# A change to a kernel

A Trainium2 kernel in Tile for eight cores. Each change is traced through the code before it is run; then its result is given, and at the end why.

## The inputs

From the reference program:

~~~python
kernel_name = 'mk_adj_resnorm_d2_adj_1024_38a92d'
def setup_float32(seed: int = 0):
    np.random.seed(seed)
    _w = jnp.asarray
    def _rec_inputs():
        import jax
        import jax.numpy as jnp
        _gk = jax.random.key(0)
        x = -0.0003929 + 0.9999 * jax.random.normal(jax.random.fold_in(_gk, 1), (32, 512, 1024), jnp.float32)
        _w = (1.0 + jnp.arange(512, dtype=jnp.float32)) ** -0.5
        _w = _w / _w.mean()
        _pij = jnp.clip(0.0625 * _w[:, None] * _w[None, :], 0.0, 1.0)
        _a = jax.random.uniform(jax.random.fold_in(_gk, 2), (512, 512)) < _pij
        _a = jnp.logical_or(_a, jnp.swapaxes(_a, -1, -2))
        _a = jnp.logical_or(_a, jnp.eye(512, dtype=bool))
        _af = _a.astype(jnp.float32)
        _af = _af * jax.random.uniform(jax.random.fold_in(_gk, 3), (512, 512), jnp.float32, 0.05, 0.198159)
        adj = _af
        return x, adj
    x, adj = _rec_inputs()
    def _L0_gnn_setup():
        import jax, jax.numpy as jnp
        import numpy as np
        NEG_SLOPE = 0.01
        key = jax.random.key(0)
        k1, k2, k3, k4, k5 = jax.random.split(key, 5)
        B, C, N, O = (32, 512, 1024, 512)
        x = jax.random.normal(k1, (B, C, N), dtype=jnp.float32)
        wq = jax.random.normal(k2, (C,), dtype=jnp.float32) * (1.0 / np.sqrt(C))
        wk = jax.random.normal(k3, (C,), dtype=jnp.float32) * (1.0 / np.sqrt(C))
        wm = jax.random.normal(k4, (O, C), dtype=jnp.float32) * (1.0 / np.sqrt(C))
        bm = jax.random.normal(k5, (O,), dtype=jnp.float32) * 0.01
        return {'x': x, 'wq': wq, 'wk': wk, 'wm': wm, 'bm': bm}
    _L0_gnn_all = _L0_gnn_setup()
    _L0_gnn_in = {k: v for k, v in _L0_gnn_all.items() if k in ('wq', 'wk', 'bm', )}
    del _L0_gnn_all
    def _L1_gnn_setup():
        import jax, jax.numpy as jnp
        import numpy as np
        DIM = 199
        K_HOP = 3
        def _khop_support(n, k):
            A = np.eye(n, dtype=np.float64)
            idx = np.arange(n)
            A[idx, (idx + 1) % n] = 1.0
            A[(idx + 1) % n, idx] = 1.0
            S = np.linalg.matrix_power(A, k)
            return (S > 0).astype(np.float32)
        key = jax.random.key(0)
        kx, kk = jax.random.split(key)
        batch, n, f = (256, DIM, 1024)
        x = jax.random.normal(kx, (batch, n, f), dtype=jnp.float32)
        support = jnp.asarray(_khop_support(n, K_HOP))
        limit = float(np.sqrt(6.0 / (n + n)))
        kernel = jax.random.uniform(kk, (n, n), minval=-limit, maxval=limit, dtype=jnp.float32)
        bias = jnp.zeros((f,), dtype=jnp.float32)
        return {'x': x, 'support': support, 'kernel': kernel, 'bias': bias}
    _L1_gnn_all = _L1_gnn_setup()
    _L1_gnn_in = {k: v for k, v in _L1_gnn_all.items() if k in ('bias', )}
    del _L1_gnn_all
    return {
        "x": x,
        "adj": adj,
        "L0_gnn_wq": _L0_gnn_in["wq"],
        "L0_gnn_wk": _L0_gnn_in["wk"],
        "L0_gnn_bm": _L0_gnn_in["bm"],
        "L1_gnn_bias": _L1_gnn_in["bias"],
    }
def setup_inputs():
    return {k: jnp.asarray(v).astype(jnp.bfloat16) for k, v in setup_float32(0).items()}
~~~

## The kernel

This version passes the check below.

~~~python
import contextlib
import concourse.bass as bass
import concourse.tile as tile
from concourse import mybir
from concourse.libnrt import (
    PhysicalAddress,
    get_dma_mask_from_physical,
    logical_to_physical_core_id,
)
from concourse.masks import make_identity
BF = mybir.dt.bfloat16
F32 = mybir.dt.float32
ALU = mybir.AluOpType
ACTF = mybir.ActivationFunctionType
AX = mybir.AxisListType
ET = mybir.EngineType
P = 128
NB = 4
C = 512
N = 1024
CT = C // P
NT = N // P
S = 3
EPS = 1e-5
SLOPE = 0.01
def input_shard_spec():
    return {"x": (("core_a", "core_b", "hbm"), None, None)}
def kernel(tc, ins, outs):
    nc = tc.nc
    x, adj = ins["x"], ins["adj"]
    wq, wk, bm, bias = ins["L0_gnn_wq"], ins["L0_gnn_wk"], ins["L0_gnn_bm"], ins["L1_gnn_bias"]
    out = outs[0]
    with (
        tc.tile_pool(name="const", bufs=1) as const,
        tc.tile_pool(name="xp", bufs=1) as xp,
        tc.tile_pool(name="wk", bufs=2) as wp,
        tc.tile_pool(name="one", bufs=1) as op,
        tc.tile_pool(name="small", bufs=4) as sp,
        tc.tile_pool(name="psb", bufs=3, space=bass.MemoryType.PSUM) as psb,
        tc.tile_pool(name="psy", bufs=2, space=bass.MemoryType.PSUM) as psy,
        tc.tile_pool(name="rx", bufs=1) as rx,
        contextlib.ExitStack() as stack,
    ):
        slots = [rx.tile([P, 7, N], BF, name=f"slot{i}") for i in range(S)]
        cc = stack.enter_context(
            tc.collective(replica_groups=[list(range(8))], shared_outs=[t[:] for t in slots], sems=2 * S)
        )
        arrived, freed = cc.sems[:S], cc.sems[S:]
        nc.scalar.preload_act_table_set("natural_log_exp_and_others")
        xs = [xp.tile([P, CT, N], BF, name=f"x{b}") for b in range(NB)]
        adj_sb = const.tile([P, CT, C], BF, name="adj_sb")
        rows = const.tile([12, P], BF, name="rows")
        bias_bf = const.tile([P, N], BF, name="bias_bf")
        nc.sync.dma_start(out=adj_sb[:], in_=adj[:, :].rearrange("(t p) m -> p t m", p=P))
        nc.scalar.dma_start(out=rows[0:4, :], in_=wq[:].rearrange("(t p) -> t p", p=P))
        nc.scalar.dma_start(out=rows[4:8, :], in_=wk[:].rearrange("(t p) -> t p", p=P))
        nc.scalar.dma_start(out=rows[8:12, :], in_=bm[:].rearrange("(t p) -> t p", p=P))
        for b in range(NB):
            nc.sync.dma_start(out=xs[b][:], in_=x[b].rearrange("(t p) n -> p t n", p=P))
        nc.scalar.dma_start(out=bias_bf[:], in_=bias[:].partition_broadcast(P))
        epst = const.tile([P, 1], F32, name="epst")
        nc.vector.memset(epst[:], EPS)
        ident = const.tile([P, P], BF, name="ident")
        make_identity(nc, ident[:])
        wmT = const.tile([P, CT, C], BF, name="wmT")
        for t in range(CT):
            pt = psy.tile([P, C], BF, name="pt", tag="y")
            for o in range(CT):
                nc.tensor.transpose(pt[:, o * P:(o + 1) * P], adj_sb[:, o, t * P:(t + 1) * P], ident[:])
            nc.vector.tensor_copy(wmT[:, t, :], pt[:])
        vt = psy.tile([P, 12], BF, name="vt", tag="y")
        nc.tensor.transpose(vt[:], rows[:], ident[0:12, 0:12])
        wqk = const.tile([P, CT, 2], BF, name="wqk")
        nc.vector.tensor_copy(wqk[:].rearrange("p t j -> p j t"), vt[:, 0:8].rearrange("p (j t) -> p j t", j=2))
        nbm = const.tile([P, CT], F32, name="nbm")
        nc.vector.tensor_scalar(nbm[:], vt[:, 8:12], -1.0, None, ALU.mult)
        w2 = const.tile([P, CT, C], BF, name="w2")
        for t in range(CT):
            nc.vector.tensor_tensor(w2[:, t, :], adj_sb[:, t, :], adj_sb[:, t, :], ALU.mult)
            blk = w2[:, t, t * P:(t + 1) * P]
            nc.vector.tensor_tensor(blk, blk, ident[:], ALU.add)
        ys, wts, dinv, x1s, zst = {}, {}, {}, {}, {}
        def y_stage(b, nts):
            if b not in ys:
                ys[b] = (
                    wp.tile([P, NT, C], BF, name="y"),
                    psy.tile([P, NT, 2], F32, name="qk", tag="qk", bufs=1) if False else None,
                )
            yt = ys[b][0]
            for j in nts:
                py = psy.tile([P, C], F32, name="py", tag="y")
                for t in range(CT):
                    nc.tensor.matmul(py[:], lhsT=xs[b][:, t, j * P:(j + 1) * P], rhs=wmT[:, t, :],
                                     start=(t == 0), stop=(t == CT - 1))
                nc.scalar.activation(yt[:, j, :], py[:], ACTF.Copy, scale=bcol[b][:, j:j + 1])
        bcol, acol, abrow = {}, {}, {}
        def qk_stage(b):
            pq = psy.tile([P, NT, 2], F32, name="pq", tag="y")
            for j in range(NT):
                for t in range(CT):
                    nc.tensor.matmul(pq[:, j, :], lhsT=xs[b][:, t, j * P:(j + 1) * P], rhs=wqk[:, t, :],
                                     start=(t == 0), stop=(t == CT - 1))
            qk = sp.tile([P, NT, 2], F32, name="qk")
            nc.vector.tensor_copy(qk[:], pq[:])
            q, k = qk[:, :, 0], qk[:, :, 1]
            qm = sp.tile([P, 1], BF, name="qm")
            nc.vector.reduce_max(qm[:], q, AX.X)
            pm = psy.tile([P, P], F32, name="pm", tag="y")
            nc.tensor.matmul(pm[:], lhsT=qm[:, 0:1].to_broadcast([P, P]), rhs=ident[:], start=True, stop=True)
            qmax = sp.tile([P, 1], F32, name="qmax")
            nc.vector.reduce_max(qmax[:], pm[:], AX.X)
            s = sp.tile([P, NT], F32, name="s")
            nc.vector.tensor_scalar(s[:], q, qmax[:, 0:1], None, ALU.subtract)
            tp = sp.tile([P, 2, NT], F32, name="tp")
            nc.vector.tensor_scalar(tp[:, 0, :], k, qmax[:, 0:1], 0.0, ALU.add, ALU.min)
            nc.vector.tensor_scalar(tp[:, 1, :], k, qmax[:, 0:1], 0.0, ALU.add, ALU.max)
            ac = sp.tile([P, NT], F32, name="ac")
            bc = sp.tile([P, NT], F32, name="bc")
            nc.scalar.activation(ac[:], s[:], ACTF.Exp, scale=1.0 - SLOPE)
            nc.scalar.activation(bc[:], s[:], ACTF.Exp, scale=SLOPE)
            ab = sp.tile([P, 2, NT], BF, name="ab")
            nc.scalar.activation(ab[:, 0, :], tp[:, 0, :], ACTF.Exp, scale=1.0 - SLOPE)
            nc.scalar.activation(ab[:, 1, :], tp[:, 1, :], ACTF.Exp, scale=-(1.0 - SLOPE))
            bcb = sp.tile([P, NT], BF, name="bcb")
            nc.vector.tensor_copy(bcb[:], bc[:])
            AB = wp.tile([P, 2, N], BF, name="AB")
            for h in range(2):
                pb = psb.tile([P, N], F32, name="pb", tag="big")
                for j in range(NT):
                    nc.tensor.matmul(pb[:, j * P:(j + 1) * P], lhsT=ab[:, h, j:j + 1].to_broadcast([P, P]),
                                     rhs=ident[:], start=True, stop=True)
                nc.scalar.copy(AB[:, h, :], pb[:])
            bcol[b], acol[b], abrow[b] = bc, ac, (AB, bcb)
        def w_stage(b):
            AB, _ = abrow[b]
            wt = wp.tile([P, NT, N], BF, name="wt")
            for j in range(NT):
                nc.vector.tensor_scalar(wt[:, j, :], AB[:, 0, :], acol[b][:, j:j + 1], None, ALU.mult)
                nc.vector.tensor_tensor(wt[:, j, :], wt[:, j, :], AB[:, 1, :], ALU.max)
            wts[b] = wt
        ones32 = const.tile([P, P], BF, name="ones32")
        nc.vector.memset(ones32[:], 1.0 / 32.0)
        def d_stage(b):
            _, bcb = abrow[b]
            pd = psb.tile([P, N], F32, name="pd", tag="big")
            for h in range(2):
                for j in range(NT):
                    g = 32 * (j % 4)
                    nc.tensor.matmul(pd[g:g + 32, h * 512:(h + 1) * 512], lhsT=bcb[:, j:j + 1].to_broadcast([P, 32]),
                                     rhs=wts[b][:, j, h * 512:(h + 1) * 512], start=(j < 4), stop=(j >= 4),
                                     tile_position=(0, g))
            db = op.tile([P, N], BF, name="db")
            nc.scalar.copy(db[:], pd[:])
            pe = psb.tile([P, N], F32, name="pe", tag="big")
            for h in range(2):
                nc.tensor.matmul(pe[:, h * 512:(h + 1) * 512], lhsT=ones32[:], rhs=db[:, h * 512:(h + 1) * 512],
                                 start=True, stop=True)
            di = wp.tile([P, N], F32, name="di")
            nc.scalar.activation(di[:], pe[:], ACTF.Ln)
            nc.scalar.activation(di[:], di[:], ACTF.Exp, scale=-1.0)
            dinv[b] = di
        def ln_tail(src, sm, dst, on_act):
            nm = sp.tile([P, 1], F32, name="nm")
            nc.vector.tensor_scalar(nm[:], sm[:], -1.0 / N, None, ALU.mult)
            junk = wp.tile([P, N], BF, name="junk")
            sq = sp.tile([P, 1], F32, name="sq")
            nc.scalar.activation(junk[:], src, ACTF.Square, bias=nm[:, 0:1], accum_out=sq[:])
            rs = sp.tile([P, 1], F32, name="rs")
            nc.scalar.activation(rs[:], sq[:], ACTF.Ln, scale=1.0 / N, bias=epst[:, 0:1])
            nc.scalar.activation(rs[:], rs[:], ACTF.Exp, scale=-0.5)
            if on_act:
                nb = sp.tile([P, 1], F32, name="nb")
                nc.vector.tensor_tensor(nb[:], nm[:], rs[:], ALU.mult)
                nc.scalar.activation(dst, src, ACTF.Identity, bias=nb[:, 0:1], scale=rs[:, 0:1])
            else:
                nc.vector.tensor_scalar(dst, src, nm[:, 0:1], rs[:, 0:1], ALU.add, ALU.mult)
        def agg_stage(b, t):
            pa = psb.tile([P, N], F32, name="pa", tag="big")
            for h in range(2):
                for j in range(NT):
                    nc.tensor.matmul(pa[:, h * 512:(h + 1) * 512], lhsT=ys[b][0][:, j, t * P:(t + 1) * P],
                                     rhs=wts[b][:, j, h * 512:(h + 1) * 512], start=(j == 0), stop=(j == NT - 1))
            z = wp.tile([P, N], F32, name="z")
            nc.vector.tensor_tensor(z[:], pa[:], dinv[b][:], ALU.mult)
            zs = sp.tile([P, 1], F32, name="zs")
            nc.vector.scalar_tensor_tensor(z[:], z[:], nbm[:, t:t + 1], xs[b][:, t, :], ALU.max, ALU.add,
                                           accum_out=zs[:])
            if b not in x1s:
                x1s[b] = wp.tile([P, CT, N], BF, name="x1")
            ln_tail(z[:], zs, x1s[b][:, t, :], True)
        def out_stage(b, t):
            po = psb.tile([P, N], F32, name="po", tag="big")
            for h in range(2):
                for j in range(CT):
                    nc.tensor.matmul(po[:, h * 512:(h + 1) * 512], lhsT=w2[:, j, t * P:(t + 1) * P],
                                     rhs=x1s[b][:, j, h * 512:(h + 1) * 512], start=(j == 0), stop=(j == CT - 1))
            u = wp.tile([P, N], F32, name="u")
            us = sp.tile([P, 1], F32, name="us")
            nc.vector.scalar_tensor_tensor(u[:], po[:], 1.0, bias_bf[:], ALU.mult, ALU.add, accum_out=us[:])
            ln_tail(u[:], us, xs[b][:, t, :], False)
        order = contextlib.ExitStack()
        order.enter_context(tc.manual_schedule(engines={ET.PE}))
        qk_stage(0)
        w_stage(0)
        y_stage(0, range(NT))
        for b in range(NB):
            if b + 1 < NB:
                qk_stage(b + 1)
            d_stage(b)
            for t in range(CT):
                agg_stage(b, t)
                if b >= 1:
                    out_stage(b - 1, t)
                if b + 1 < NB:
                    y_stage(b + 1, range(2 * t, 2 * t + 2))
                if t == 0 and b + 1 < NB:
                    w_stage(b + 1)
        for t in range(CT):
            out_stage(NB - 1, t)
        order.close()
        K = NB * CT
        ov = out.rearrange("(r b) c n -> b c r n", b=NB)
        order2 = contextlib.ExitStack()
        order2.enter_context(tc.manual_schedule(engines={ET.SP, ET.Pool}))
        for arm in tc.SwitchCoreId([ET.Pool, ET.SP], n=256):
            rank = arm.logical % 8
            base = arm.logical - rank
            peers = [
                PhysicalAddress.from_phys(logical_to_physical_core_id(base + r, arm.node_id_4), node_id=arm.node_id_4)
                for r in range(8)
            ]
            if rank:
                dst = peers[0]
                mask = get_dma_mask_from_physical(arm.pa.phys, dst.phys)
                for k in range(K):
                    b, t = divmod(k, CT)
                    s = k % S
                    if k >= S:
                        cc.wait_inc(freed[s], 2, block_collective=True)
                    cc.remote_dma(slots[s][:, rank - 1, :], xs[b][:, t, :], remote_sem=arrived[s],
                                  pid=dst.pnc, routing_id=dst.rid, dma_engine_mask=mask)
            else:
                total = sum(get_dma_mask_from_physical(p.phys, arm.pa.phys).bit_count() for p in peers[1:])
                cc.wait_entry_barrier(synchronizes=[t[:] for t in slots])
                for k in range(K):
                    b, t = divmod(k, CT)
                    s = k % S
                    rows_ = slice(t * P, (t + 1) * P)
                    nc.sync.dma_start(out=ov[b, rows_, 0, :], in_=xs[b][:, t, :])
                    cc.wait_inc(arrived[s], total, acquire=[slots[s][:]])
                    nc.sync.dma_start(out=ov[b, rows_, 1:8, :], in_=slots[s][:])
                    if k + S < K:
                        cc.remote_sem_update_broadcast(freed[s], release=[slots[s][:]])
                for s in range(S):
                    cc.wait_inc(freed[s], 2 * len(range(s, K - S, S)), block_collective=True)
        order2.close()
~~~

## The check

Each version is built for the chip and then run in the instruction-level simulator with its race detector on. The run must end, and the outputs must be finite and agree with the reference within bounds. A version can fail by a data race, a semaphore race, a deadlock, NaN or inf, wrong values, a read of memory that it has not written, or a refusal by the build. The simulator fills memory that was never written with NaN and refuses most reads of bytes that still belong to an earlier tile. Tile gives a tile its slot at its first write; tiles of one tag take their slots in the order in which the code first writes them, while other ready work may be reordered; a deadlock over slots is found when the kernel is built.

## Change 1, to the kernel above

~~~diff
--- before.py
+++ after.py
@@ -46,55 +46,75 @@
             tc.collective(replica_groups=[list(range(8))], shared_outs=[t[:] for t in slots], sems=2 * S)
         )
         arrived, freed = cc.sems[:S], cc.sems[S:]
-        nc.scalar.preload_act_table_set("natural_log_exp_and_others")
         xs = [xp.tile([P, CT, N], BF, name=f"x{b}") for b in range(NB)]
         adj_sb = const.tile([P, CT, C], BF, name="adj_sb")
         rows = const.tile([12, P], BF, name="rows")
         bias_bf = const.tile([P, N], BF, name="bias_bf")
-        nc.sync.dma_start(out=adj_sb[:], in_=adj[:, :].rearrange("(t p) m -> p t m", p=P))
         nc.scalar.dma_start(out=rows[0:4, :], in_=wq[:].rearrange("(t p) -> t p", p=P))
         nc.scalar.dma_start(out=rows[4:8, :], in_=wk[:].rearrange("(t p) -> t p", p=P))
+        nc.sync.dma_start(out=adj_sb[:], in_=adj[:, :].rearrange("(t p) m -> p t m", p=P))
+        for h in range(2):
+            cols = slice(h * 512, (h + 1) * 512)
+            nc.sync.dma_start(out=xs[0][:, :, cols], in_=x[0].rearrange("(t p) n -> p t n", p=P)[:, :, cols])
         nc.scalar.dma_start(out=rows[8:12, :], in_=bm[:].rearrange("(t p) -> t p", p=P))
-        for b in range(NB):
+        for b in range(1, NB):
             nc.sync.dma_start(out=xs[b][:], in_=x[b].rearrange("(t p) n -> p t n", p=P))
-        nc.scalar.dma_start(out=bias_bf[:], in_=bias[:].partition_broadcast(P))
+        nc.sync.dma_start(out=bias_bf[:], in_=bias[:].partition_broadcast(P))
+        nc.scalar.preload_act_table_set("natural_log_exp_and_others")
+        warm = const.tile([P, 512], BF, name="warm")
+        nc.vector.memset(warm[:], 0.0)
         epst = const.tile([P, 1], F32, name="epst")
         nc.vector.memset(epst[:], EPS)
+        ones32 = const.tile([P, P], BF, name="ones32")
+        nc.vector.memset(ones32[:], 1.0 / 32.0)
         ident = const.tile([P, P], BF, name="ident")
         make_identity(nc, ident[:])
-        wmT = const.tile([P, CT, C], BF, name="wmT")
-        for t in range(CT):
-            pt = psy.tile([P, C], BF, name="pt", tag="y")
-            for o in range(CT):
-                nc.tensor.transpose(pt[:, o * P:(o + 1) * P], adj_sb[:, o, t * P:(t + 1) * P], ident[:])
-            nc.vector.tensor_copy(wmT[:, t, :], pt[:])
+        order = contextlib.ExitStack()
+        order.enter_context(tc.manual_schedule(engines={ET.PE}))
+        pw = psb.tile([P, N], F32, name="pw", tag="big")
+        for i in range(8):
+            nc.tensor.matmul(pw[:, (i % 2) * 512:(i % 2 + 1) * 512], lhsT=warm[:, 0:P], rhs=warm[:],
+                             start=True, stop=True)
         vt = psy.tile([P, 12], BF, name="vt", tag="y")
-        nc.tensor.transpose(vt[:], rows[:], ident[0:12, 0:12])
+        nc.tensor.transpose(vt[:, 0:8], rows[0:8, :], ident[0:8, 0:8])
         wqk = const.tile([P, CT, 2], BF, name="wqk")
         nc.vector.tensor_copy(wqk[:].rearrange("p t j -> p j t"), vt[:, 0:8].rearrange("p (j t) -> p j t", j=2))
+        wmT = const.tile([P, CT, C], BF, name="wmT")
+        pts = [psb.tile([P, 2, C], BF, name="pt", tag="big") for _ in range(2)]
+        for t in range(CT):
+            for o in range(CT):
+                nc.tensor.transpose(pts[t // 2][:, t % 2, o * P:(o + 1) * P], adj_sb[:, o, t * P:(t + 1) * P],
+                                    ident[:])
+        nc.vector.tensor_copy(wmT[:, 0:2, :], pts[0][:])
+        nc.scalar.copy(wmT[:, 2:4, :], pts[1][:])
         nbm = const.tile([P, CT], F32, name="nbm")
-        nc.vector.tensor_scalar(nbm[:], vt[:, 8:12], -1.0, None, ALU.mult)
         w2 = const.tile([P, CT, C], BF, name="w2")
-        for t in range(CT):
-            nc.vector.tensor_tensor(w2[:, t, :], adj_sb[:, t, :], adj_sb[:, t, :], ALU.mult)
-            blk = w2[:, t, t * P:(t + 1) * P]
-            nc.vector.tensor_tensor(blk, blk, ident[:], ALU.add)
-        ys, wts, dinv, x1s, zst = {}, {}, {}, {}, {}
-        def y_stage(b, nts):
+        def late_weights():
+            vb = psy.tile([P, 12], BF, name="vb", tag="y")
+            nc.tensor.transpose(vb[:], rows[:], ident[0:12, 0:12])
+            nc.vector.tensor_scalar(nbm[:], vb[:, 8:12], -1.0, None, ALU.mult)
+            for t in range(CT):
+                nc.vector.tensor_tensor(w2[:, t, :], adj_sb[:, t, :], adj_sb[:, t, :], ALU.mult)
+                blk = w2[:, t, t * P:(t + 1) * P]
+                nc.vector.tensor_tensor(blk, blk, ident[:], ALU.add)
+        ys, wts, dinv, x1s, pqs, qks = {}, {}, {}, {}, {}, {}
+        bcol, acol, abcol, abrow, pds = {}, {}, {}, {}, {}
+        late = []
+        def y_stage(b, js, wide=False):
             if b not in ys:
-                ys[b] = (
-                    wp.tile([P, NT, C], BF, name="y"),
-                    psy.tile([P, NT, 2], F32, name="qk", tag="qk", bufs=1) if False else None,
-                )
-            yt = ys[b][0]
-            for j in nts:
-                py = psy.tile([P, C], F32, name="py", tag="y")
+                ys[b] = wp.tile([P, NT, C], BF, name="y")
+            if wide:
+                big = psb.tile([P, N], F32, name="pyw", tag="big")
+            for i, j in enumerate(js):
+                py = big[:, i * C:(i + 1) * C] if wide else psy.tile([P, C], F32, name="py", tag="y")[:]
                 for t in range(CT):
-                    nc.tensor.matmul(py[:], lhsT=xs[b][:, t, j * P:(j + 1) * P], rhs=wmT[:, t, :],
+                    nc.tensor.matmul(py, lhsT=xs[b][:, t, j * P:(j + 1) * P], rhs=wmT[:, t, :],
                                      start=(t == 0), stop=(t == CT - 1))
-                nc.scalar.activation(yt[:, j, :], py[:], ACTF.Copy, scale=bcol[b][:, j:j + 1])
-        bcol, acol, abrow = {}, {}, {}
-        def qk_stage(b):
+                if wide:
+                    late.append((j, py))
+                else:
+                    nc.scalar.activation(ys[b][:, j, :], py, ACTF.Copy, scale=bcol[b][:, j:j + 1])
+        def qk_mm(b):
             pq = psy.tile([P, NT, 2], F32, name="pq", tag="y")
             for j in range(NT):
                 for t in range(CT):
@@ -102,9 +122,14 @@
                                      start=(t == 0), stop=(t == CT - 1))
             qk = sp.tile([P, NT, 2], F32, name="qk")
             nc.vector.tensor_copy(qk[:], pq[:])
+            qm = sp.tile([P, 1], BF, name="qm")
+            nc.vector.reduce_max(qm[:], qk[:, :, 0], AX.X)
+            qks[b] = (qk, qm)
+            bcol[b] = sp.tile([P, NT], F32, name="bc")
+            acol[b] = sp.tile([P, NT], F32, name="ac")
+        def qk_max(b):
+            qk, qm = qks[b]
             q, k = qk[:, :, 0], qk[:, :, 1]
-            qm = sp.tile([P, 1], BF, name="qm")
-            nc.vector.reduce_max(qm[:], q, AX.X)
             pm = psy.tile([P, P], F32, name="pm", tag="y")
             nc.tensor.matmul(pm[:], lhsT=qm[:, 0:1].to_broadcast([P, P]), rhs=ident[:], start=True, stop=True)
             qmax = sp.tile([P, 1], F32, name="qmax")
@@ -114,34 +139,32 @@
             tp = sp.tile([P, 2, NT], F32, name="tp")
             nc.vector.tensor_scalar(tp[:, 0, :], k, qmax[:, 0:1], 0.0, ALU.add, ALU.min)
             nc.vector.tensor_scalar(tp[:, 1, :], k, qmax[:, 0:1], 0.0, ALU.add, ALU.max)
-            ac = sp.tile([P, NT], F32, name="ac")
-            bc = sp.tile([P, NT], F32, name="bc")
-            nc.scalar.activation(ac[:], s[:], ACTF.Exp, scale=1.0 - SLOPE)
-            nc.scalar.activation(bc[:], s[:], ACTF.Exp, scale=SLOPE)
             ab = sp.tile([P, 2, NT], BF, name="ab")
             nc.scalar.activation(ab[:, 0, :], tp[:, 0, :], ACTF.Exp, scale=1.0 - SLOPE)
             nc.scalar.activation(ab[:, 1, :], tp[:, 1, :], ACTF.Exp, scale=-(1.0 - SLOPE))
+            nc.scalar.activation(bcol[b][:], s[:], ACTF.Exp, scale=SLOPE)
+            nc.scalar.activation(acol[b][:], s[:], ACTF.Exp, scale=1.0 - SLOPE)
             bcb = sp.tile([P, NT], BF, name="bcb")
-            nc.vector.tensor_copy(bcb[:], bc[:])
+            nc.vector.tensor_copy(bcb[:], bcol[b][:])
+            abcol[b] = (ab, bcb)
+        def ab_rows(b):
             AB = wp.tile([P, 2, N], BF, name="AB")
             for h in range(2):
                 pb = psb.tile([P, N], F32, name="pb", tag="big")
                 for j in range(NT):
-                    nc.tensor.matmul(pb[:, j * P:(j + 1) * P], lhsT=ab[:, h, j:j + 1].to_broadcast([P, P]),
+                    nc.tensor.matmul(pb[:, j * P:(j + 1) * P], lhsT=abcol[b][0][:, h, j:j + 1].to_broadcast([P, P]),
                                      rhs=ident[:], start=True, stop=True)
                 nc.scalar.copy(AB[:, h, :], pb[:])
-            bcol[b], acol[b], abrow[b] = bc, ac, (AB, bcb)
+            abrow[b] = AB
         def w_stage(b):
-            AB, _ = abrow[b]
+            AB = abrow[b]
             wt = wp.tile([P, NT, N], BF, name="wt")
             for j in range(NT):
                 nc.vector.tensor_scalar(wt[:, j, :], AB[:, 0, :], acol[b][:, j:j + 1], None, ALU.mult)
                 nc.vector.tensor_tensor(wt[:, j, :], wt[:, j, :], AB[:, 1, :], ALU.max)
             wts[b] = wt
-        ones32 = const.tile([P, P], BF, name="ones32")
-        nc.vector.memset(ones32[:], 1.0 / 32.0)
-        def d_stage(b):
-            _, bcb = abrow[b]
+        def d_sum(b):
+            bcb = abcol[b][1]
             pd = psb.tile([P, N], F32, name="pd", tag="big")
             for h in range(2):
                 for j in range(NT):
@@ -151,9 +174,11 @@
                                      tile_position=(0, g))
             db = op.tile([P, N], BF, name="db")
             nc.scalar.copy(db[:], pd[:])
+            pds[b] = db
+        def d_inv(b):
             pe = psb.tile([P, N], F32, name="pe", tag="big")
             for h in range(2):
-                nc.tensor.matmul(pe[:, h * 512:(h + 1) * 512], lhsT=ones32[:], rhs=db[:, h * 512:(h + 1) * 512],
+                nc.tensor.matmul(pe[:, h * 512:(h + 1) * 512], lhsT=ones32[:], rhs=pds[b][:, h * 512:(h + 1) * 512],
                                  start=True, stop=True)
             di = wp.tile([P, N], F32, name="di")
             nc.scalar.activation(di[:], pe[:], ACTF.Ln)
@@ -174,12 +199,15 @@
                 nc.scalar.activation(dst, src, ACTF.Identity, bias=nb[:, 0:1], scale=rs[:, 0:1])
             else:
                 nc.vector.tensor_scalar(dst, src, nm[:, 0:1], rs[:, 0:1], ALU.add, ALU.mult)
-        def agg_stage(b, t):
-            pa = psb.tile([P, N], F32, name="pa", tag="big")
-            for h in range(2):
-                for j in range(NT):
-                    nc.tensor.matmul(pa[:, h * 512:(h + 1) * 512], lhsT=ys[b][0][:, j, t * P:(t + 1) * P],
-                                     rhs=wts[b][:, j, h * 512:(h + 1) * 512], start=(j == 0), stop=(j == NT - 1))
+        def agg_mm(b, ts):
+            pas = {t: psb.tile([P, N], F32, name="pa", tag="big") for t in ts}
+            for j in range(NT):
+                for t in ts:
+                    for h in range(2):
+                        nc.tensor.matmul(pas[t][:, h * 512:(h + 1) * 512], lhsT=ys[b][:, j, t * P:(t + 1) * P],
+                                         rhs=wts[b][:, j, h * 512:(h + 1) * 512], start=(j == 0), stop=(j == NT - 1))
+            return pas
+        def agg_ln(b, t, pa):
             z = wp.tile([P, N], F32, name="z")
             nc.vector.tensor_tensor(z[:], pa[:], dinv[b][:], ALU.mult)
             zs = sp.tile([P, 1], F32, name="zs")
@@ -188,35 +216,72 @@
             if b not in x1s:
                 x1s[b] = wp.tile([P, CT, N], BF, name="x1")
             ln_tail(z[:], zs, x1s[b][:, t, :], True)
-        def out_stage(b, t):
-            po = psb.tile([P, N], F32, name="po", tag="big")
-            for h in range(2):
-                for j in range(CT):
-                    nc.tensor.matmul(po[:, h * 512:(h + 1) * 512], lhsT=w2[:, j, t * P:(t + 1) * P],
-                                     rhs=x1s[b][:, j, h * 512:(h + 1) * 512], start=(j == 0), stop=(j == CT - 1))
-            u = wp.tile([P, N], F32, name="u")
-            us = sp.tile([P, 1], F32, name="us")
-            nc.vector.scalar_tensor_tensor(u[:], po[:], 1.0, bias_bf[:], ALU.mult, ALU.add, accum_out=us[:])
-            ln_tail(u[:], us, xs[b][:, t, :], False)
-        order = contextlib.ExitStack()
-        order.enter_context(tc.manual_schedule(engines={ET.PE}))
-        qk_stage(0)
+        def agg_stage(b, t):
+            agg_ln(b, t, agg_mm(b, [t])[t])
+        def out_stage(b, ts):
+            pos = {t: psb.tile([P, N], F32, name="po", tag="big") for t in ts}
+            for js in (range(CT - 1), [CT - 1]):
+                for t in ts:
+                    for j in js:
+                        for h in range(2):
+                            nc.tensor.matmul(pos[t][:, h * 512:(h + 1) * 512], lhsT=w2[:, j, t * P:(t + 1) * P],
+                                             rhs=x1s[b][:, j, h * 512:(h + 1) * 512],
+                                             start=(j == 0), stop=(j == CT - 1))
+            for t in ts:
+                u = wp.tile([P, N], F32, name="u")
+                us = sp.tile([P, 1], F32, name="us")
+                nc.vector.scalar_tensor_tensor(u[:], pos[t][:], 1.0, bias_bf[:], ALU.mult, ALU.add, accum_out=us[:])
+                ln_tail(u[:], us, xs[b][:, t, :], False)
+        qk_mm(0)
+        y_stage(0, [0, 1], wide=True)
+        qk_max(0)
+        y_stage(0, [2, 3], wide=True)
+        for j, py in late:
+            nc.scalar.activation(ys[0][:, j, :], py, ACTF.Copy, scale=bcol[0][:, j:j + 1])
+        ab_rows(0)
         w_stage(0)
-        y_stage(0, range(NT))
-        for b in range(NB):
-            if b + 1 < NB:
-                qk_stage(b + 1)
-            d_stage(b)
-            for t in range(CT):
-                agg_stage(b, t)
-                if b >= 1:
-                    out_stage(b - 1, t)
-                if b + 1 < NB:
-                    y_stage(b + 1, range(2 * t, 2 * t + 2))
-                if t == 0 and b + 1 < NB:
-                    w_stage(b + 1)
-        for t in range(CT):
-            out_stage(NB - 1, t)
+        y_stage(0, range(4, NT))
+        pas = agg_mm(0, [0, 1])
+        late_weights()
+        d_sum(0)
+        qk_mm(1)
+        d_inv(0)
+        for t in (0, 1):
+            agg_ln(0, t, pas[t])
+        qk_max(1)
+        agg_stage(0, 2)
+        ab_rows(1)
+        w_stage(1)
+        y_stage(1, range(0, 3))
+        agg_stage(0, 3)
+        y_stage(1, range(3, NT))
+        for b in range(1, NB):
+            more = b + 1 < NB
+            d_sum(b)
+            out_stage(b - 1, [0])
+            d_inv(b)
+            agg_stage(b, 0)
+            if more:
+                qk_mm(b + 1)
+            out_stage(b - 1, [1])
+            if more:
+                qk_max(b + 1)
+            agg_stage(b, 1)
+            if more:
+                ab_rows(b + 1)
+                w_stage(b + 1)
+            out_stage(b - 1, [2])
+            if more:
+                y_stage(b + 1, range(0, 2))
+            agg_stage(b, 2)
+            if more:
+                y_stage(b + 1, range(2, 4))
+            out_stage(b - 1, [3])
+            agg_stage(b, 3)
+            if more:
+                y_stage(b + 1, range(4, NT))
+        out_stage(NB - 1, [0, 1, 2])
+        out_stage(NB - 1, [3])
         order.close()
         K = NB * CT
         ov = out.rearrange("(r b) c n -> b c r n", b=NB)
~~~

### Trace

1. The hunks, in order.
 - Setup: the activation-table preload moves after the loads. x[0] loads in two column halves on SP, and the bias load moves from ACT to SP. `warm` [128,512] BF is new, and `ones32` moves up.
 - PE's manual schedule opens earlier. `pw` (tag "big") takes 8 matmuls. `vt` gets only columns 0:8. `wmT` is built through two `pts` tiles (tag "big"), one copied by DVE and one by ACT.
 - `late_weights` holds `vb` (tag "y"), `nbm` and `w2`.
 - `y_stage` gains a wide form (tag "big") with deferred activations in `late`.
 - `qk_stage` splits into `qk_mm`, `qk_max`, `ab_rows`. `d_stage` splits into `d_sum`, `d_inv`. `agg_stage` splits into `agg_mm`, `agg_ln`. `out_stage` takes a list of t.
 - The main sequence is reordered. The collective tail is untouched.

2. Loads. `xs[0][:, :, cols]` for h=0 and h=1 covers columns 0:512 and 512:1024, so all of xs[0] is written. `range(1, NB)` covers the other three. Destination and source are both [128,4,512]. `rows` gets partitions 0:4, 4:8, 8:12 as before. `bias_bf` is still written before any `out_stage`. The SP manual schedule begins only at `order2`, after these loads. This closes.

3. Warm matmuls. `nc.vector.memset(warm[:], 0.0)` writes all 512 columns before `lhsT=warm[:, 0:P], rhs=warm[:]`. Outputs alternate columns 0:512 and 512:1024 of a 4 KiB tile, one 2 KiB bank each, all with `start=True`. Nothing reads `pw`. Its slot is free after its last write, and the next user writes through the same in-order PE. `warm` adds 1 KiB of SBUF per partition. The large tiles come to about 32 KiB for xs, 16 for const, 100 for the "wk" pool, 2 for db and 42 for slots, some 192 KiB before a few KiB of small tiles. The Trainium skill's SBUF page gives about 208 KiB usable, so the margin exceeds 5 KiB.

4. `vt`. The transpose of `rows[0:8, :]` with `ident[0:8, 0:8]` gives [128,8] into `vt[:, 0:8]`. Are the unwritten columns 8:12 still read? The only reader of `vt` is `vt[:, 0:8].rearrange(...)`. `nbm` now reads `vb[:, 8:12]`, and `nc.tensor.transpose(vb[:], rows[:], ident[0:12, 0:12])` writes all 12 columns. Closed.

5. `pts`. Each is [128,2,512] BF = 2 KiB, one bank inside a two-bank "big" slot. t=0,1 write `pts[0]`; t=2,3 write `pts[1]`, with 128-column offsets at o·128. Each run of 128 bf16 elements is even and word-aligned, so the PSUM page's pairing rule for 2-byte transposes does no harm. DVE copies two planes to `wmT[:, 0:2, :]`, ACT two to `wmT[:, 2:4, :]`. Shapes agree, and all of `wmT` is written before the first `y_stage`. The tiles lie in different slots, so the DVE read of one and PE write of the other share no bank.

6. Wide `y_stage`. With js=[0,1], `py` is `big[:, 0:512]` then `big[:, 512:1024]`, one bank each, t from 0 to 3 with start at 0 and stop at 3. The second call uses js=[2,3] and a fresh `big`. `late` then holds j=0..3, and the loop writes `ys[0][:, j, :]` with `bcol[0]`. Is `bcol[0]` written by then? It is created in `qk_mm(0)` and written in `qk_max(0)`, which precedes the loop. `range(4, NT)` fills j=4..7. All eight planes exist before `agg_mm(0, [0, 1])`. In the narrow form, `big` is never evaluated.

7. Can "big" (three slots) lock up in the prologue? `pw`, `pts[0]` and `pts[1]` fill three. The first `pyw` takes the slot `pw` gave up; the second waits for a wmT copy. `pb` h=0 takes another, and `pb` h=1 needs a slot released by the h=0 copy or by late activations. The late activations need `bcol[0]`, whose chain runs through pq, pm (tag "y"), DVE and ACT. The PE work feeding it stands earlier in PE order. No cycle.

8. The tightest spot is `agg_mm(0,[0,1])`, which takes two slots. They are held until `agg_ln` multiplies by `dinv[0]`, which needs `d_inv(0)`. In between, `d_sum(0)` takes the third slot with `pd`, released by `nc.scalar.copy(db[:], pd[:])`, and `pe` needs a slot. If slots rotated strictly, counting from pw=0 puts pa at 1 and 2, pd at 0 and pe at 1, on a live `pa`, a cycle. Allocation, however, takes slots from a free pool, so `pe` takes the slot `pd` released. The db copy depends on pd alone. Then `di`, `z` and both `pa` releases follow. Closed, on that allocation rule.

9. "y" tag, two one-bank slots: vt, pq, pm, py×4, vb, pq(1), pm(1), py and so on. Each is written right after its tile call. Readers are DVE copies or an ACT activation whose `bcol[b]` was set by an earlier `qk_max(b)`. In the loop, `qk_max(b + 1)` stands before `y_stage(b + 1, range(0, 2))`. PSUM totals 3·2+2·1 = 8 banks, unchanged.

10. Accumulation interleaving. `agg_mm` for ts=[0,1] writes j=0 for t0h0, t0h1, t1h0, t1h1, then j=1. These are four open groups in four banks, and `start=(j == 0)` clears only its own bank. `out_stage` with [0,1,2] runs j=0..2 for each t, then j=3 for each t: six groups in six banks, start at j=0, stop at j=3. The zero-region rule of the PSUM page is kept. The third `po` can wait for `pa(3,3)`, whose release needs only `dinv[3]` and DVE. No cycle there.

11. Double-buffered SBUF tags.
 - `ys[2]` is first written at b=1 after `out_stage(0,[2])`, over ys[0], whose last reader `agg_stage(0,3)` came earlier on PE.
 - `wts[2]` replaces wts[0], read last by the same stage. `AB(2)` replaces AB(0), read by `w_stage(0)`.
 - `x1s[2]` is written at b=2 over x1s[0], read last by `out_stage(0,[3])` at b=1.
 - `di` at b reuses b-2.
 - `db` has one slot: db(1) follows `d_inv(0)`, and each `d_inv(b)` precedes `d_sum(b+1)`.
 - Three `u` tiles pass through two slots in write order, each freed by its own `ln_tail`.
 - `bc`, `ac`, `ab`, `bcb`, `qk` and `qm` have four slots for four batches.

12. Are inputs overwritten early? `out_stage(b-1, ...)` writes `xs[b-1]`. Its readers are qk_mm, y_stage and the residual read in `agg_ln(b-1, t)`. All four agg stages of b-1 precede the first out_stage of b-1. `x1s[b-1]` is likewise complete by then.

13. Late weights. `late_weights()` precedes the first `agg_ln`, which reads `nbm`, and every `out_stage`, which reads `w2`. `adj_sb` is never overwritten. The values of exp, w, d and y are computed by the same formulas; only order differs. `ones32` is written before `d_inv`. The loop indices cover every y plane (0:3 and 3:8 for b=1; 0:2, 2:4, 4:8 later) and out t=0..3 for b=0..3.

14. Collective tail. Slots, semaphores and counts are unchanged; it reads `xs[b][:, t, :]` after `ln_tail` has written it, under the same names.

15. Weighing. No unwritten read, shared bank or slot cycle was found. The riskiest new access is the `pe` tile while both `pa` tiles are live; it closes with `nc.scalar.copy(db[:], pd[:])` freeing the third slot. The remaining risk is a build-time slot deadlock. The forecast is that the version passes.

Verdict before the run: it passes the check (chance of passing: 88 in 100).

### Result

The version passed the check.

## Why change 1 passed

A near version read memory that it had not written, or went out of bounds:

~~~text
concourse.bass_interp.WorkerFailure: Worker process crashed during simulation: 1 (exit code 1), 2 (exit code 1), 3 (exit code 1), 4 (exit code 1), 5 (exit code 1), 6 (exit code 1), 7 (exit code 1), 8 (exit code 1)
Worker 1 raised RuntimeError: Attempt to read data for sbuf tensor bc_228 (id: 26) accessed memory that's uninitialized
(The other workers' errors are in this exception's `raised`, and on stderr.)
~~~

From that version to this one:

~~~diff
--- before.py
+++ after.py
@@ -100,4 +100,5 @@
         ys, wts, dinv, x1s, pqs, qks = {}, {}, {}, {}, {}, {}
         bcol, acol, abcol, abrow, pds = {}, {}, {}, {}, {}
+        late = []
         def y_stage(b, js, wide=False):
             if b not in ys:
@@ -110,5 +111,8 @@
                     nc.tensor.matmul(py, lhsT=xs[b][:, t, j * P:(j + 1) * P], rhs=wmT[:, t, :],
                                      start=(t == 0), stop=(t == CT - 1))
-                nc.scalar.activation(ys[b][:, j, :], py, ACTF.Copy, scale=bcol[b][:, j:j + 1])
+                if wide:
+                    late.append((j, py))
+                else:
+                    nc.scalar.activation(ys[b][:, j, :], py, ACTF.Copy, scale=bcol[b][:, j:j + 1])
         def qk_mm(b):
             pq = psy.tile([P, NT, 2], F32, name="pq", tag="y")
@@ -233,4 +237,6 @@
         qk_max(0)
         y_stage(0, [2, 3], wide=True)
+        for j, py in late:
+            nc.scalar.activation(ys[0][:, j, :], py, ACTF.Copy, scale=bcol[0][:, j:j + 1])
         ab_rows(0)
         w_stage(0)
~~~

The easiest place to break is the first wide call. `y_stage(0, [0, 1], wide=True)` is traced before `qk_max(0)`, so its matmuls run ahead of the batch's scale column. At that point `bcol[0]` exists only as a tile made by `bcol[b] = sp.tile([P, NT], F32, name="bc")` in `qk_mm`. Its only write is `nc.scalar.activation(bcol[b][:], s[:], ACTF.Exp, scale=SLOPE)` in `qk_max`.

The line that keeps it right is `late.append((j, py))`. It stores the PSUM slice and defers the scaled copy to `for j, py in late:`, which stands after `qk_max(0)`. All four entries, j=0 to 3, then read a written `bcol[0]`.

The near version called the same `nc.scalar.activation(ys[b][:, j, :], py, ACTF.Copy, scale=bcol[b][:, j:j + 1])` inside the loop, wide or not. For j=0 and 1 it read `bc` before any write was traced, so no earlier write existed to wait for. The message names "sbuf tensor bc_228" as uninitialized; the only reads of a `bc` tile that are traced before its write are this activation's with j=0 and 1. The wide call for j=2 and 3 follows `qk_max(0)` and was safe there.

The deciding rule comes from code order and the message: a read traced before its tile's first write finds bytes that the tile has not written.

On a chip. No chip run of this version is shown, and a pass in the simulator leaves that open.

The trace in hindsight. The forecast was right. Step 6 decided it: it asked whether `bcol[0]` is written before the loop over `late` and closed on `qk_max(0)`, the point where the near version failed. Step 9 is false in "Readers are DVE copies or an ACT activation": `pm` is read by `nc.vector.reduce_max(qmax[:], pm[:], AX.X)` and `vb` by `nc.vector.tensor_scalar(nbm[:], vb[:, 8:12], -1.0, None, ALU.mult)`; its ordering conclusion stands. Step 10 says too much in "needs only `dinv[3]` and DVE": the multiply that frees `pa(3,3)` also needs one of the two `z` slots, freed by the ACT Identity in an earlier `ln_tail`; that work is traced earlier, so no cycle follows. The recount of step 8 holds: eleven "big" tiles from `pw` to `pe`, with `pe` on a live `pa` under strict rotation. That step rested on free-pool allocation, and the result settles the doubt, since the build found no slot cycle. Step 15 ranked `pe` as riskiest, while the near failure was at `bc`.

To carry over. When a stage is split so that matmuls move ahead of the stage that computes a scale, check that every evacuation reading that scale is still traced after its first write, not merely after the tile() call.
